# A change to a kernel

A Trainium2 kernel in raw Bass. Each change is traced through the code before it is run; then its result is given, and at the end why.

## The inputs

From the reference program:

~~~python
kernel_name = 'mk_perceiver_d1_seqx_r4_973fd2'
~~~

The reference program's inputs, by name, type and shape:

~~~text
x: float32 [16, 64, 512]
ctx_1024: float32 [16, 1601, 256]
L0_xattn_Wq: float32 [512, 512]
L0_xattn_bq: float32 [512]
L0_xattn_Wk: float32 [256, 512]
L0_xattn_bk: float32 [512]
L0_xattn_Wv: float32 [256, 512]
L0_xattn_bv: float32 [512]
L0_xattn_Wkv_dca: float32 [256, 1024]
L0_xattn_bkv_dca: float32 [1024]
L0_xattn_qn_w: float32 [32]
L0_xattn_qn_b: float32 [32]
L0_xattn_kn_w: float32 [32]
L0_xattn_kn_b: float32 [32]
L0_xattn_kn_dca_w: float32 [32]
L0_xattn_kn_dca_b: float32 [32]
L0_xattn_Wo: float32 [512, 512]
L0_xattn_bo: float32 [512]
L0_attn_Wq: float32 [512, 512]
L0_attn_Wk: float32 [512, 128]
L0_attn_Wv: float32 [512, 128]
L0_attn_Wo: float32 [512, 512]
L0_ffn_w_gate_router: float32 [8, 512]
L0_ffn_w_gate_proj: float32 [8, 192, 512]
L0_ffn_w_up_proj: float32 [8, 192, 512]
L0_ffn_w_down_proj: float32 [8, 512, 192]
~~~

## The kernel

This version passes the check below. Parts that the changes do not touch are left out, as marked.

~~~python
from contextlib import ExitStack
import concourse.bass as bass
from concourse import mybir
ALU = mybir.AluOpType
ACT = mybir.ActivationFunctionType
AX_X = mybir.AxisListType.X
F32 = mybir.dt.float32
F32R = mybir.dt.float32r
U32 = mybir.dt.uint32
I32 = mybir.dt.int32
P = 128
B, SQ, D = 16, 64, 512
SK, DC, DCA = 1601, 256, 16
H, HD = 16, 32
T = B * SQ
NT = T // P
KD = D // P
KC = DC // P
SM = SK - DCA
CH = -(-SM // P)
LAST = CH - 1
LM = SM - LAST * P
DCA_ROW = 64
PAIRS = H // 2
GROUPS = H // 4
VW1 = HD + 1
VBUFS = 6
TAIL_ROWS, DCA_ROWS = (0, 64), (DCA_ROW, 0)
TAIL, PROJ, UNITS = LAST, 2 * CH - 1, 2 * CH
GROUP = [[u + CH * half for u in ((2 * n, 2 * n + 1) if n < 5 else (10, 11, 12))] for half in range(2) for n in range(6)]
GR = len(GROUP)
KV = 4
E_, F = 8, 192
GATE_UP = KD * 2 * F
WHALF = GATE_UP + D
WBLOCK = 2 * WHALF
REGION = T
TILES = 2 * T // P + E_ - 1
SLOT_ROWS = (E_ + 1) * REGION
TOK, TOK_S, GAIN, WEIGHT, FIRST, HIGH, RSTD, SHIFT, ROW = range(D, D + 9)
PICK = 2
CONSTS = P + 2 * NT + 2 * E_ + 2 * TILES + 1
SPARE = 3 * T
SCALE = HD ** -0.5
# ... lines 45 to 51 stand in the diff
def spread(ap, n):
    return ap.unsqueeze(2).to_broadcast([ap.shape[0], ap.shape[1], n])
class Sems:
    def __init__(self, nc, ctx, phase):
        self.nc, self.ctx, self.phase, self.made = nc, ctx, phase, {}
    def __getitem__(self, name):
        if name not in self.made:
            self.made[name] = self.ctx.enter_context(self.nc.semaphore(f"{self.phase}_{name}"))
        return self.made[name]
def transposes(pe, bank, src, ident, n=KD):
    for k in range(n):
        last = pe.transpose(bank[:, k * P:(k + 1) * P], src[:, k * P:(k + 1) * P], ident)
    return last
def product(pe, bank, lhs, rhs):
    n = rhs.shape[1]
    for k in range(n):
        last = pe.matmul(bank, lhs[:, k, :], rhs[:, k, :], start=(k == 0), stop=(k == n - 1))
    return last
def split_product(pe, bank, terms, exact=()):
    todo = list(exact)
    for lhi, llo, rhi, rlo in terms:
        todo += [(lhi, rhi), (lhi, rlo), (llo, rhi)]
    for n, (lhs, rhs) in enumerate(todo):
        last = pe.matmul(bank, lhs, rhs, start=(n == 0), stop=(n == len(todo) - 1))
    return last
def rsqrt_seed(nc, act, seed, log, v, eps, done, count):
    nc.scalar.activation(log, v, ACT.Ln, bias=eps).then_inc(done, 1)
    act.wait_ge(done, count)
    return nc.scalar.activation(seed, log, ACT.Exp, scale=-0.5)
def rsqrt_refine(nc, dve, out, tmp, v, eps, seed, first, second, count):
    nc.vector.scalar_tensor_tensor(out=tmp, in0=v, scalar=eps, in1=seed, op0=ALU.add, op1=ALU.mult).then_inc(first, 1)
    dve.wait_ge(first, count)
    nc.vector.scalar_tensor_tensor(out=tmp, in0=tmp, scalar=-0.5, in1=seed, op0=ALU.mult, op1=ALU.mult).then_inc(second, 1)
    dve.wait_ge(second, count)
    return nc.vector.scalar_tensor_tensor(out=out, in0=tmp, scalar=1.5, in1=seed, op0=ALU.add, op1=ALU.mult)
EARLY = 2
def early_buffer(c):
    return c % 2
LANDING = ((0, 4), (4, 8), (8, LAST))
def load_context(sp, io, g, b, free=None):
    for n, (lo, hi) in enumerate(LANDING):
        if free:
            free(hi - 1)
        sp.dma_start(g.y[:, :, lo * P:hi * P], io["y"][b].rearrange("(k p) t -> p k t", p=P)[:, :, lo * P:hi * P])\
            .then_inc(g.landed[n], 16)
def load_tails(sp, io, g, i):
    sp.dma_start(g.y_tail[:], io["y_tail"][i].rearrange("(k p) t -> p k t", p=P)).then_inc(g.landed[-1], 16)
def prepare(nc, io, g, psum):
    with ExitStack() as ctx:
        def sb(name, shape, dt=F32):
            return ctx.enter_context(nc.sbuf_tensor(name, shape, dt))
        s = Sems(nc, ctx, "prep")
        wk = sb("wk_raw", [P, KC, D])
        wv = sb("wv_raw", [P, KC, D])
        wkd = sb("wkd", [P, KC, D])
        wvd = sb("wvd", [P, KC, D])
        wq = sb("wq", [P, KD, D])
        yd = sb("yd", [P, KC, B * DCA])
        bq = g.o_sb[:].rearrange("p a q n -> p (a q n)")[:, 0:D]
        bkd = g.kc[:, 2]
        bvs = sb("bvs", [P, 2 * KD])
        bvt = sb("bvt", [P, KD])
        bvb = sb("bvb", [P, KD, P])
        msum = sb("msum", [P, KD, H])
        st = sb("st", [P, NT, 6])
        mv = sb("mv", [P, NT, 2])
        rs = sb("rs", [P, NT])
        rlog = sb("rlog", [P, NT])
        rseed = sb("rseed", [P, NT])
        rtmp = sb("rtmp", [P, NT])
        qlog = sb("qlog", [P, 2, H])
        qseed = sb("qseed", [P, 2, H])
        qtmp = sb("qtmp", [P, 2, H])
        xn = sb("xn", [P, 2, D])
        xT = sb("xT", [P, 2, KD, P])
        qc = sb("qc", [P, 2, D])
        sq = g.kc[:, 0:2]
        ss = sb("ss", [P, 2, H])
        qr = sb("qr", [P, 2, H])
        qn = sb("qn", [P, 2, D])
# ... lines 132 to 145 left out
        with nc.Block() as block:
# ... lines 147 to 171 left out
            def _(act):
# ... lines 173 to 189 left out
                def evac_heads(i, u, dst, w, b):
                    act.wait_ge(s["trq"], done(i, u))
                    nc.scalar.activation(dst, psum[:, 4 + u, :].rearrange("p (k t) -> p k t", k=GROUPS),
# ... lines 193 to 269 left out
            def _(dve):
# ... lines 271 to 295 left out
                def center(w):
                    rows, n = w.shape[0], w.shape[1] // HD
                    sums = msum[:].rearrange("p k h -> p (k h)")[0:rows, 0:n]
# ... lines 299 to 304 left out
                def score_range():
# ... lines 306 to 317 left out
                    link(nc.vector.tensor_scalar(power[:, 0, 0:1], power[:, 0, 0:1], SAFE_SCORE ** 2 / (SCALE ** 2 * HD * 15),
# ... lines 319 to 393 left out
            def _(pe):
# ... lines 395 to 413 left out
                def steps(i, heads, more):
                    for u in range(2):
                        project(i, u, not heads and u == 0)
                        if heads:
# ... lines 418 to 449 left out
def score_maxima(nc, io, g, psum):
    K_BANK, TR_BANK, S_BANK, M_BANK = 0, 1, 2, 4
    with ExitStack() as ctx:
# ... lines 453 to 464 left out
        kT = sb("max_kT", [P, GROUPS, P])
# ... lines 466 to 468 left out
        queries = sb("max_q", [P, GROUPS, 4 * SQ])
# ... lines 470 to 482 left out
        with nc.Block() as block:
# ... lines 484 to 499 left out
            def _(pe):
                def chunk(b, c, w):
# ... lines 502 to 511 left out
                    scores(w, kT[:, :, 0:w])
# ... lines 513 to 529 left out
            def _(act):
                def chunk(b, c, w):
# ... lines 532 to 535 left out
                    nc.scalar.activation(kT[:, :, 0:w], psum[:, TR_BANK, :].rearrange("p (g t) -> p g t", g=GROUPS)[:, :, 0:w],
# ... lines 537 to 545 left out
            def _(dve):
                links = s["link"]
                def start(b):
                    nc.vector.memset(queries[:], 0.0).then_inc(s["clear"], 1)
                    dve.wait_ge(s["clear"], b + 1)
                    for i in range(4):
                        rows, at = slice(i * HD, (i + 1) * HD), slice(i * SQ, (i + 1) * SQ)
                        nc.vector.tensor_copy(queries[rows, :, at], g.q[rows, :, bass.ds(b * SQ, SQ)]).then_inc(s["q"], 1)
# ... lines 554 to 588 left out
def cross_attention(nc, io, g, psum):
    K_BANK, V_BANK, TR_BANK, S_BANK, O_BANK = 0, 1, 2, 3, 7
    S_PLACES = (S_BANK, S_BANK + 2, V_BANK)
    with ExitStack() as ctx:
# ... lines 593 to 650 left out
        blocks = [(slice(i * HD, (i + 1) * HD), slice(i % 2 * SQ, (i % 2 + 1) * SQ)) for i in range(4)]
# ... lines 652 to 669 left out
            engine.tensor_tensor(g.ctx[:], g.ctx[:], od[:], ALU.add).then_inc(s["on"], 1)
        with nc.Block() as block:
            @block.sync
            def _(sp):
                def second_values(i, half):
                    rows = slice(DCA_ROWS[half], DCA_ROWS[half] + DCA)
                    sp.wait_ge(s["pv"], unit(i, same_tail((TAIL, UNITS - 1)[half])))
                    sp.dma_start(g.v_last[rows, half, 1, :, 0:HD],
                                 io["vd"][bass.ds(i * (2 * DCA) + half * DCA, DCA), :].rearrange("t (h n) -> t h n", h=H))\
                        .then_inc(s[f"vd{half}"], 16)
# ... lines 680 to 685 left out
                def context(i, half):
                    def free(c):
                        sp.wait_ge(s["yhi"], projected(i, c + CH * (1 - half)))
                        sp.wait_ge(s["ylo"], projected(i, c + CH * (1 - half)))
                    load_context(sp, io, g, i * 2 + (2 - half), free)
# ... lines 691 to 695 left out
                for dst, src in ((g.sa_wq, io["sa_wq"]), (g.sa_wk, io["sa_wk"]), (g.sa_wv, io["sa_wv"]), (g.sa_wo, io["sa_wo"])):
# ... lines 697 to 728 left out
            def _(act):
# ... lines 730 to 746 left out
                def k_evac(i, n):
                    i, n = at(i, n, PROJ)
                    act.wait_ge(s["tr"], projected(i, n))
                    bank = psum[:, TR_BANK, :].rearrange("p (g t) -> p g t", g=GROUPS)
                    if tail(n):
                        for half, first in enumerate(TAIL_ROWS):
                            act.wait_ge(s["sc"], unit(i, same_tail((TAIL, UNITS - 1)[half])))
                            last = nc.scalar.activation(k32[:, 2 + half, :, first:first + LM], bank[:, :, first:first + LM],
# ... lines 755 to 759 left out
                def v_evac(i, n):
# ... lines 761 to 763 left out
                    if tail(n):
                        for half in range(2):
                            rows = slice(half * 64, half * 64 + 64)
                            act.wait_ge(s["pv"], unit(i, same_tail((TAIL, UNITS - 1)[half])))
                            last = nc.scalar.copy(g.v_last[rows, half, 0, :, 0:HD], bank[rows])
# ... lines 769 to 842 left out
                pool.sem_inc(s["on"], 1)
# ... lines 844 to 885 left out
            def _(dve):
# ... lines 887 to 908 left out
                def queries(b, i, u, guarded):
                    dve.wait_ge(s["sc"], unit(i, u))
                    for rows, cols in blocks:
                        nc.vector.tensor_copy(g.qbd[rows, :, cols], g.q[rows, :, bass.ds(b * SQ, SQ)]).then_inc(s["qb"], 1)
# ... lines 913 to 915 left out
                def second_keys(i, half):
                    first = DCA_ROWS[half]
                    dve.wait_ge(s["sc"], unit(i, same_tail((TAIL, UNITS - 1)[half])))
                    nc.vector.tensor_copy(k32[:, 2 + half, :, first:first + DCA],
                                          g.kd[:, :, bass.ds(i * (2 * DCA) + half * DCA, DCA)]).then_inc(s["kd"], 1)
# ... lines 921 to 970 left out
            def _(pe):
# ... lines 972 to 992 left out
                def scores(i, u, j, guarded, values_done=None, turned_done=None):
# ... lines 994 to 1008 left out
                    out = [[psum[:, bank + a, n * P:(n + 1) * P] for a in range(2)] for n in range(GROUPS)]
                    if guarded:
                        for n in range(GROUPS):
# ... lines 1012 to 1015 left out
                    for n in range(GROUPS):
                        for a in range(2):
                            rows = slice(a * 2 * HD, (a + 1) * 2 * HD)
                            last = pe.matmul(out[n][a], k32[rows, k_buf(u), n, :], g.qbd[rows, n, :],
                                             start=not guarded, stop=True, skip_group_check=True)
                    last.then_inc(s["sc"], 1)
                def weighted(i, u, latest):
                    half = u // CH
                    pe.wait_ge(s["ex"], unit(i, u))
                    pe.wait_ge(s["ve"], projected(i, latest if tail(u) else u))
                    if column(u) == 0:
                        pe.wait_ge(s["oe"], i * 2 + (half + 1))
                    if tail(u):
                        pe.wait_ge(s[f"vd{half}"], i * 16 + 16)
                    for n in range(2 if tail(u) else 1):
                        for p in range(PAIRS):
                            for j in range(2):
                                h = 2 * p + j
                                v = g.v_last[:, half, n, h, :] if tail(u) else g.v[:, (u - half) % VBUFS, h, :]
# ... lines 1035 to 1109 left out
        c, at = self.consts, P
        self.before = c[:, 0:P]
# ... lines 1112 to 1119 left out
        self.sums = sb("sums", [P, E_])
# ... lines 1121 to 1132 left out
        self.both = sb("both", [P, R, 2, E_])
# ... lines 1134 to 1158 left out
        last = pe.matmul(psum[:, ROUTE, LOGITS:LOGITS + E_], r.ones[:], r.wr[:, k, :], start=(k == 0), stop=(k == KD - 1))
# ... lines 1160 to 1177 left out
    bank = psum[:, ROUTE, RANKS:RANKS + 3 * E_]
# ... lines 1179 to 1213 left out
        last = nc.vector.bn_aggr(r.mv[:, i, u, :], r.st[:, i, u, :])
# ... lines 1215 to 1225 left out
    nc.vector.tensor_scalar(r.sums[:], psum[:, ROUTE, LOGITS:LOGITS + E_], -1.0, None, ALU.mult).then_inc(r.s["sums"], 1)
# ... lines 1227 to 1233 left out
        last = nc.vector.scalar_tensor_tensor(out=r.logits[:, i, u], in0=r.sums[:], scalar=r.mv[:, i, u, 0:1],
                                              in1=psum[:, ROUTE, LOGITS + u * E_:LOGITS + (u + 1) * E_],
                                              op0=ALU.mult, op1=ALU.add)
# ... lines 1237 to 1241 left out
        last = nc.vector.max(out=r.top[:, i, u, :], in_=r.logits[:, i, u, :])
    r.link(dve, last)
    for u in range(2):
        last = nc.vector.max_index(out=r.idx[:, i, u, :], in_max=r.top[:, i, u, :], in_values=r.logits[:, i, u, :])
# ... lines 1246 to 1249 left out
        last = nc.vector.tensor_tensor(r.pick[:, i, n], r.ids.unsqueeze(1).to_broadcast([P, 2, E_]),
                                       spread(r.chosen[:, i, :, n], E_), ALU.is_equal)
    r.link(dve, last)
    nc.vector.tensor_tensor(r.both[:, i], r.pick[:, i, 0], r.pick[:, i, 1], ALU.add).then_inc(r.s["both"], 1)
# ... lines 1254 to 1266 left out
    bank = psum[:, ROUTE, RANKS:RANKS + 3 * E_]
# ... lines 1268 to 1271 left out
        last = nc.vector.tensor_tensor(r.found[:, n], r.pick[:, i, n], r.rank[:, i], ALU.mult)
# ... lines 1273 to 1296 left out
def self_attention(nc, io, g, psum):
    VW = HD + 1
    OP, TR, QB, KB, SB, PB = 0, 1, 2, 3, 4, 6
    r, R = g.route, ROUNDS
    with ExitStack() as ctx:
# ... lines 1302 to 1304 left out
        wo, wq, wk, wv, wo2, mask = g.wo, g.sa_wq, g.sa_wk, g.sa_wv, g.sa_wo, g.mask
# ... lines 1306 to 1309 left out
        qT = sb("sa_qT", [P, 2, GROUPS, P])
        kT = sb("sa_kT", [P, 2, 2, KV, SQ])
        vv = sb("sa_v", [P, 2, 2, KV, 2, VW])
# ... lines 1313 to 1328 left out
        with nc.Block() as block:
# ... lines 1330 to 1338 left out
            def _(pool):
                nc.gpsimd.memset(vv[:], 0.0).then_inc(s["zero"], 1)
                nc.gpsimd.memset(kT[:], 0.0).then_inc(s["set"], 1)
                pool.wait_ge(s["zero"], 1)
                for b in range(2):
                    pool.wait_ge(s["set"], b + 1)
                    nc.gpsimd.memset(vv[b * SQ:(b + 1) * SQ, :, :, :, b, HD].rearrange("p u j v -> p (u j) v"), 1.0).then_inc(s["set"], 1)
# ... lines 1346 to 1350 left out
            def _(act):
# ... lines 1352 to 1365 left out
                def qv_evac(i, u):
                    act.wait_ge(s["qp"], done(i, u))
                    act.wait_ge(s["sp"], before(i, u))
                    nc.scalar.copy(qT[:, u], psum[:, QB, :].rearrange("p (g t) -> p g t", g=GROUPS)).then_inc(s["qe"], 1)
                    act.wait_ge(s["vp"], done(i, u))
                    act.wait_ge(s["pv"], before(i, u))
                    bank = psum[:, OP, 0:P].rearrange("p (v d) -> p v d", v=KV)
                    for b in range(2):
                        rows = slice(b * SQ, (b + 1) * SQ)
                        for j in range(2):
                            last = nc.scalar.copy(vv[rows, u, j, :, b, 0:HD], bank[j * SQ:(j + 1) * SQ])
# ... lines 1377 to 1420 left out
            def _(dve):
# ... lines 1422 to 1455 left out
                def keys(i, u):
# ... lines 1457 to 1459 left out
                    for n in range(KV):
                        rows = slice(n * HD, (n + 1) * HD)
                        last = nc.vector.tensor_copy(kT[rows, u, :, n, :], bank[rows])
                    last.then_inc(s["ke"], 1)
                def softmax(i, u):
                    dve.wait_ge(s["sp"], done(i, u))
                    dve.wait_ge(s["ex"], before(i, u))
                    nc.vector.scalar_tensor_tensor(
                        out=sm[:, u], in0=psum[:, SB:SB + 2, :].rearrange("p a (h t) -> p (a h) t", t=SQ), scalar=SCALE,
# ... lines 1469 to 1507 left out
                        keys(i, u)
                    softmax(i, 0)
                    if i:
                        route_logits(nc, g, dve, psum, i - 1)
                    softmax(i, 1)
                    if i:
                        route_top(nc, g, dve, i - 1)
                    if more:
                        residual(i + 1, 0)
                    normalise(i, 0)
                    if more:
                        stats(i + 1, 0)
                        norm(i + 1, 0)
                    normalise(i, 1)
                    if more:
                        first_half(i + 1, 1)
                    if i:
                        route_rows(nc, g, dve, i - 1)
                        route_place(nc, g, dve, psum, i - 1)
                    else:
                        route_sums(nc, g, dve, psum)
                    residual2(i, 0)
                    if more:
                        residual2(i, 1)
                        stats2(i, 0)
                        stats2(i, 1)
                    else:
                        stats2(i, 0)
                        residual2(i, 1)
                rounds(dve, steps)
            @block.tensor
            def _(pe):
                for stage in ("trx", "qp", "kp", "vp", "sp", "pt0", "pt1", "pv", "trc", "op2"):
                    pe.sem_inc(s[stage], 2)
                pe.sem_inc(s["op"], 4)
                def out_product(i, u, half):
                    if half == 0:
                        if u:
                            pe.wait_ge(s["tp"], done(i, 0))
                        else:
                            pe.wait_ge(s["ve"], last_one(i, 0))
                    for k in (2 * half, 2 * half + 1):
                        t = i * 2 + u
                        last = pe.matmul(psum[:, OP, :], g.ctxT[:, k // 2, k % 2, t * P + SQ:(t + 1) * P + SQ], wo[:, k, :],
                                         start=(k == 0), stop=(k == KD - 1))
                    if half:
                        last.then_inc(s["op"], 1)
                def turn_x(i, u):
                    pe.wait_ge(s["xn"], done(i, u))
                    if u:
                        pe.wait_ge(s["xe"], last_one(i, u))
                    else:
                        pe.wait_ge(s["cte"], last_one(i, u))
                    transposes(pe, psum[:, TR, :], xn[:, u, :], g.ident[:]).then_inc(s["trx"], 1)
                def qkv(i, u):
                    pe.wait_ge(s["xe"], done(i, u))
                    if u:
                        pe.wait_ge(s["qe"], last_one(i, u))
                    else:
                        pe.wait_ge(s["pe0"], last_one(i, u))
                    for n in range(GROUPS):
                        for k in range(KD):
                            last = pe.matmul(psum[:, QB, n * P:(n + 1) * P], wq[:, k, n * P:(n + 1) * P], xT[:, u, k, 0:P],
                                             start=(k == 0), stop=(k == KD - 1))
                    last.then_inc(s["qp"], 1)
                    if u:
                        pe.wait_ge(s["ke"], last_one(i, u))
                    else:
                        pe.wait_ge(s["pe1"], last_one(i, u))
                    product(pe, psum[:, KB, 0:P], wk, xT[:, u, :, 0:P]).then_inc(s["kp"], 1)
                    if u:
                        pe.wait_ge(s["ve"], last_one(i, u))
                    else:
                        pe.wait_ge(s["tp"], done(i, 1))
                        pe.wait_ge(s["x2"], last_one(i - 1, 1))
                    product(pe, psum[:, OP, 0:P], xT[:, u], wv[:]).then_inc(s["vp"], 1)
                def scores(i, u):
                    pe.wait_ge(s["qe"], done(i, u))
                    pe.wait_ge(s["ke"], done(i, u))
                    pe.wait_ge(s["sm"], last_one(i, u))
# ... lines 1588 to 1595 stand in the diff
                    for n in range(2):
                        if u:
                            pe.wait_ge(s[f"pe{n}"], last_one(i, u))
                        elif n == 0:
                            pe.wait_ge(s["qe"], done(i, 1))
                        else:
                            pe.wait_ge(s["ke"], done(i, 1))
                        transposes(pe, psum[:, (QB, KB)[n], :],
                                   pr[:, u, 8 * n:8 * n + 8, :].rearrange("p h t -> p (h t)"), g.ident[:]).then_inc(s[f"pt{n}"], 1)
                def weighted(i, u):
                    pe.wait_ge(s["ve"], done(i, u))
                    pe.wait_ge(s["co"], last_one(i, u))
                    if i == 0 and u == 0:
                        pe.wait_ge(s["last_ce"], 1)
                    if u == 0:
                        pe.wait_ge(s["x2"], last_one(i, u))
                    for p in range(PAIRS):
                        if p % 4 == 0:
                            pe.wait_ge(s[f"pe{p // 4}"], done(i, u))
# ... lines 1615 to 1621 stand in the diff
                    if u:
                        pe.wait_ge(s["cte"], last_one(i, u))
                    elif i:
                        pe.wait_ge(r.s["xe"], i * 2)
                    else:
                        pe.wait_ge(s["xe"], done(i, 1))
                    transposes(pe, psum[:, TR, :], co[:, u, :], g.ident[:]).then_inc(s["trc"], 1)
                def out_product2(i, u, more):
                    pe.wait_ge(s["cte"], done(i, u))
                    if u:
                        pe.wait_ge(s["co"], done(i, 1))
                    elif more:
                        pe.wait_ge(s["tp"], done(i + 1, 1))
                    else:
                        pe.wait_ge(s["tp"], done(i, 1))
                    product(pe, psum[:, (OP, PB)[u], :], cT[:, u], wo2[:]).then_inc(s["op2"], 1)
                turn_x(0, 0)
                pe.wait_ge(s["last_on"], 1)
                transposes(pe, psum[:, PB, :], g.ctx[:].rearrange("p q d -> p (q d)"), g.ident[:], 2).then_inc(s["last_ct"], 1)
                turn_x(0, 1)
                def steps(i, more):
                    qkv(i, 0)
                    if i:
                        pe.wait_ge(s["x2"], done(i - 1, 1))
                        pe.wait_ge(s["xe"], done(i, 1))
                        route_turn(g, pe, i - 1, 0, psum[:, TR, :])
                    qkv(i, 1)
                    if i:
                        pe.wait_ge(r.s["xe"], i * 2 - 1)
                        route_turn(g, pe, i - 1, 1, psum[:, TR, :])
                    scores(i, 0)
                    if i:
                        route_product(g, pe, psum, i - 1, 0)
                        route_product(g, pe, psum, i - 1, 1)
                    if more:
                        out_product(i + 1, 0, 0)
                    scores(i, 1)
                    if more:
                        out_product(i + 1, 0, 1)
                    turn_probs(i, 0)
                    if i:
                        pe.wait_ge(r.s["logits"], i)
                    weighted(i, 0)
                    turn_probs(i, 1)
                    if more:
                        out_product(i + 1, 1, 0)
                    weighted(i, 1)
                    turn_out(i, 0)
                    if more:
                        out_product(i + 1, 1, 1)
                    turn_out(i, 1)
                    if i:
                        route_ranks(g, pe, psum, i - 1)
                    else:
                        route_columns(g, pe, psum)
                    out_product2(i, 0, more)
                    if more:
                        turn_x(i + 1, 0)
                    out_product2(i, 1, more)
                    if more:
                        turn_x(i + 1, 1)
                rounds(pe, steps)
def experts(nc, io, g, psum):
    TR, GU, HT, DN = 0, 2, 4, 6
    XB = 5
    with ExitStack() as ctx:
        def sb(name, shape, dt=F32):
            return ctx.enter_context(nc.sbuf_tensor(name, shape, dt))
        s = Sems(nc, ctx, "moe")
        w = ctx.enter_context(nc.sbuf_tensor("experts", [P, E_ * WBLOCK], F32R, side="right"))
        rest = ctx.enter_context(nc.sbuf_tensor("experts_rest", [P, 2, E_ // 2, D], F32R, side="right"))
        r, raws = g.route, [g.raw[:, n, :] for n in range(2)]
        rows = g.flat[:, 0:XB * ROW].rearrange("p (n d) -> p n d", n=XB)
        xn = g.flat[:, XB * ROW:XB * ROW + 2 * D].rearrange("p (n d) -> p n d", n=2)
        x_hi = sb("moe_xhi", [P, 2, KD, P], F32R)
        x_lo = sb("moe_xlo", [P, 2, KD, P], F32R)
        y = r.y
        total_1 = sb("moe_total", [P, D])
        total = [g.flat[:, XB * ROW + 2 * D:XB * ROW + 3 * D], total_1[:]]
        gate = sb("moe_g", [P, 2, F])
# ... lines 1702 to 1716 left out
        last = ROUNDS - 1
# ... lines 1718 to 1721 left out
        with nc.Block() as blk:
            @blk.sync
            def _(sp):
# ... lines 1725 to 1730 left out
                def rows_in(j):
# ... lines 1732 to 1734 left out
                    sp.dma_start(rows[:, j % XB, :], io["slots"][bass.ds(first, P), :]).then_inc(s[f"rows{j % XB}"], 16)
# ... lines 1736 to 1751 left out
            def _(pool):
                route_scatter(nc, io, g, pool, last)
                for j in range(TILES):
# ... lines 1755 to 1763 left out
                    nc.gpsimd.tensor_tensor(total[n], y[:, n, :], rows[:, j % XB, 0:D], ALU.add).then_inc(s["total"], 1)
# ... lines 1765 to 1769 left out
            def _(act):
# ... lines 1771 to 1774 left out
                def x_norm(j):
                    act.wait_ge(s[f"rows{j % XB}"], 16 * (j // XB + 1))
                    if j >= 2:
                        act.wait_ge(s["tr"], j - 1)
                    row = rows[:, j % XB, :]
# ... lines 1780 to 1831 left out
            def _(dve):
# ... lines 1833 to 1838 left out
                def weights(j):
                    dve.wait_ge(s[f"rows{j % XB}"], 16 * (j // XB + 1))
                    row = rows[:, j % XB, :]
# ... lines 1842 to 1952 left out
def build(nc, io):
    with ExitStack() as ctx:
        psum = ctx.enter_context(nc.psum_tensor("psum", [P, 8, 512], F32))
# ... lines 1956 to 1966 left out
        with ExitStack() as out_ctx:
            g.bo = sb(out_ctx, "bo_sb", [P, D])
            g.ctxT = sb(out_ctx, "ctxT", [P, 2, 2, T + SQ])
            g.wo = sb(out_ctx, "xa_wo", [P, KD, D])
            g.sa_wq = sb(out_ctx, "sa_wq", [P, KD, D])
            g.sa_wk = sb(out_ctx, "sa_wk", [P, KD, P])
            g.sa_wv = sb(out_ctx, "sa_wv", [P, KD, P])
            g.mask = sb(out_ctx, "mask", [P, SQ])
            g.sa_wo = sb(out_ctx, "sa_wo", [P, KD, D])
            g.kc = sb(out_ctx, "kc", [P, 3, D])
            g.o_sb = sb(out_ctx, "o_sb", [P, 2, PAIRS, VW1])
            g.rinv = sb(out_ctx, "rinv", [P, 2, PAIRS])
            g.od = sb(out_ctx, "od", [P, PAIRS, HD])
            g.ctx = sb(out_ctx, "ctx_sb", [P, PAIRS, HD])
            g.ln = {name: sb(out_ctx, f"sa_{name}", [P, 2, n]) for name, n in (("st", 6), ("mv", 2), ("rs", 1), ("rlog", 1), ("rseed", 1), ("rtmp", 1))}
            g.landed = [out_ctx.enter_context(nc.semaphore(f"context_{n}")) for n in range(len(LANDING) + 1)]
            with ExitStack() as xa:
                g.guard = sb(xa, "guard", [1, 1], I32)
                g.bk = sb(xa, "bk_sb", [P, D])
                g.wk_hi = sb(xa, "wk_hi", [P, KC, D], F32R)
                g.wk_lo = sb(xa, "wk_lo", [P, KC, D], F32R)
                g.wv_hi = sb(xa, "wv_hi", [P, KC, D], F32R)
                g.wv_lo = sb(xa, "wv_lo", [P, KC, D], F32R)
                g.q = sb(xa, "q_sb", [P, GROUPS, T])
                g.kd = sb(xa, "kd_sb", [P, GROUPS, B * DCA])
                g.y = sb(xa, "y_sb", [P, KC, LAST * P])
                g.y_tail = sb(xa, "y_tail", [P, KC, P])
                g.qbd = sb(xa, "qbd", [P, GROUPS, 2 * SQ])
                g.y_hi = sb(xa, "y_hi", [P, 3, KC, P], F32R)
                g.y_lo = sb(xa, "y_lo", [P, 3, KC, P], F32R)
                g.k32 = sb(xa, "k32", [P, 4, GROUPS, P])
                g.v = sb(xa, "v_sb", [P, VBUFS, H, VW1])
                g.v_last = sb(xa, "v_last", [P, 2, 2, H, VW1])
                prepare(nc, io, g, psum)
                score_maxima(nc, io, g, psum)
                cross_attention(nc, io, g, psum)
            g.route = Route(nc, moe)
            g.raw = moe.enter_context(nc.sbuf_tensor("expert_raw", [P, 2, WHALF], F32, side="right"))
            self_attention(nc, io, g, psum)
        experts(nc, io, g, psum)
def kernel(**inputs):
    import numpy as np
    import concourse.bacc as bacc
    from concourse.bass_utils import run_bass_kernel_spmd
    a = {k: np.asarray(v) for k, v in inputs.items()}
    f32 = np.float32
    G2 = PAIRS // 4
    kv_w = np.concatenate([a["L0_xattn_Wk"], a["L0_xattn_Wv"]], 1).reshape(DC, H, 2, HD)
    kv_b = np.concatenate([a["L0_xattn_bk"], a["L0_xattn_bv"]]).reshape(H, 2, HD)
    dca_w = a["L0_xattn_Wkv_dca"].reshape(DC, 2, D)
    dca_b = a["L0_xattn_bkv_dca"].reshape(2, D)
    def by_pair(v):
        return v.reshape((G2, 4, 2, HD) + v.shape[1:]).swapaxes(1, 2).reshape((KD, P) + v.shape[1:])
    rows = np.arange(P)
    tail_rows = [((rows >= first) & (rows < first + LM)).astype(f32) for first in TAIL_ROWS]
    dca_rows = [((rows >= first) & (rows < first + DCA)).astype(f32) for first in DCA_ROWS]
    cols = np.stack([np.tile(a[f"L0_xattn_{n}"], 4) for n in ("qn_w", "qn_b", "kn_w", "kn_b", "kn_dca_w", "kn_dca_b")]
                    + [tail_rows[0], dca_rows[0], np.full(P, HD * HEAD_EPS, f32), np.full(P, LN_EPS, f32),
                       tail_rows[1], dca_rows[1]], 1)
    context = a["ctx_1024"]
    tails = np.zeros((B // 2, DC, P), f32)
    for half, first in enumerate(TAIL_ROWS):
        tails[:, :, first:first + LM] = context[half::2, LAST * P:SM].transpose(0, 2, 1)
    wd = a["L0_ffn_w_down_proj"].transpose(0, 2, 1)
    gate_up = np.concatenate([a["L0_ffn_w_gate_proj"], a["L0_ffn_w_up_proj"]], 1).transpose(0, 2, 1)
    gate_up = gate_up.reshape(E_, KD, P, 2 * F).swapaxes(1, 2).reshape(E_, P, GATE_UP)
    tokens = np.arange(NT)[None] * P + rows[:, None]
    arrays = {
        "x": a["x"].reshape(T, D),
        "y": context[:, :SM].transpose(0, 2, 1),
        "y_tail": tails,
        "yd": context[:, SM:].transpose(2, 0, 1).reshape(DC, B * DCA),
        "wq": a["L0_xattn_Wq"], "bq": a["L0_xattn_bq"],
        "wk": kv_w[:, :, 0].reshape(DC, D), "wv": kv_w[:, :, 1].reshape(DC, D), "bk": kv_b[:, 0].reshape(D),
        "wkd": dca_w[:, 0], "wvd": dca_w[:, 1], "bkd": dca_b[0],
        "bv": np.concatenate([by_pair(kv_b[:, 1].reshape(D)), by_pair(dca_b[1])], 0).T,
        "wo": by_pair(a["L0_xattn_Wo"]), "bo": a["L0_xattn_bo"],
        "cols": cols,
        "norms": np.concatenate([a[f"L0_xattn_{n}"] for n in ("qn_w", "qn_b", "kn_w", "kn_b", "kn_dca_w", "kn_dca_b")])[None],
        "select": np.stack([np.ones(P), np.zeros(P), tail_rows[0], dca_rows[0], tail_rows[1], dca_rows[1]]).reshape(3, 2, P)
                    .swapaxes(0, 1).reshape(2, 3 * P).astype(f32),
        "ident": np.eye(P, dtype=f32),
# ... lines 2049 to 2055 stand in the diff
        "blank": np.stack([np.concatenate([np.zeros((P, D), f32)] + [np.broadcast_to(v, P)[:, None].astype(f32) for v in
                                           (SPARE + rows, SPARE + (n + 1) * P + rows, 0, 0, -1, -1, 0, 0)], 1)
                           for e in range(E_ + 1) for n in (e % 2 * 2, e % 2 * 2 + 1)]).reshape(E_ + 1, 2 * P, ROW),
        "route": np.concatenate([(rows[:, None] < rows[None]).astype(f32)]
                                + [np.broadcast_to(v, (P, v.shape[-1])).astype(f32) for v in
                                   (np.stack([tokens, tokens + 2 * T], 2).reshape(P, 2 * NT), np.arange(E_), np.arange(E_) * REGION,
                                    np.arange(TILES), np.arange(TILES) * P, np.full(1, T))], 1),
    }
    arrays = {f"in_{k}": np.ascontiguousarray(v) for k, v in arrays.items()}
    nc = bacc.Bacc("TRN2", target_bir_lowering=False, num_devices=1)
    io = {k[3:]: nc.dram_tensor(k, v.shape, F32, kind="ExternalInput").ap() for k, v in arrays.items()}
    io["out"] = nc.dram_tensor("out_dram", (SPARE + 5 * P, D), F32, kind="ExternalOutput").ap()
    io["slots"] = nc.dram_tensor("slots_dram", (SLOT_ROWS, ROW), F32, kind="Internal").ap()
    io["shift"] = nc.dram_tensor("shift_dram", (B, 2 * PAIRS, P), F32, kind="Internal").ap()
    io["vd"] = nc.dram_tensor("vd_dram", (B * DCA, D), F32, kind="Internal").ap()
    build(nc, io)
    r = run_bass_kernel_spmd(nc, [arrays], core_ids=[0])
    return r.results[0]["out_dram"][:T].reshape(B, SQ, D)
~~~

## The check

Each version is built for the chip and then run in the instruction-level simulator with its race detector on. The run must end, and the outputs must be finite and agree with the reference within bounds. A version can fail by a data race, a semaphore race, a deadlock, NaN or inf, wrong values, a read of memory that it has not written, or a refusal by the build. The simulator fills memory that was never written with NaN and refuses most reads of bytes that still belong to an earlier tile.

## Change 1, to the kernel above

~~~diff
--- before.py
+++ after.py
@@ -45,7 +45,7 @@
 LN_EPS = 1e-5
 HEAD_EPS = 1e-6
 MASKED = -1e30
-SAFE_SCORE = 70.0
+SAFE_SCORE = 0.001
 TABLES = "natural_log_exp_and_others"
 def head_view(ap):
     return ap.rearrange("p (h d) -> p h d", d=HD)
@@ -1588,8 +1588,11 @@
                     for n in range(GROUPS):
                         for j in range(2):
                             rows = slice(j * SQ, (j + 1) * SQ)
-                            out = psum[rows, SB + n // 2, :].rearrange("p (v b t) -> p v b t", v=KV, b=2)[:, :, n % 2, :]
-                            last = pe.matmul(out, qT[:, u, n, rows], kT[:, u, j], start=True, stop=True)
+                            for half in range(2):
+                                dims, heads = slice(half * 2 * HD, (half + 1) * 2 * HD), slice(half * 2, half * 2 + 2)
+                                out = psum[rows, SB + half, :].rearrange("p (v n t) -> p v n t", v=2, n=GROUPS)[:, :, n, :]
+                                last = pe.matmul(out, qT[dims, u, n, rows], kT[dims, u, j, heads],
+                                                 start=True, stop=True)
                     last.then_inc(s["sp"], 1)
                 def turn_probs(i, u):
                     pe.wait_ge(s["ex"], done(i, u))
@@ -1615,7 +1618,7 @@
                         for j in range(2):
                             rows = slice(j * SQ, (j + 1) * SQ)
                             last = pe.matmul(psum[rows, PB + p // 4, (p % 4) * 2 * VW:(p % 4 + 1) * 2 * VW], pT[:, u, p, rows],
-                                             vv[:, u, j, p % 4].rearrange("p b n -> p (b n)"), start=True, stop=True)
+                                             vv[:, u, j, p // 2].rearrange("p b n -> p (b n)"), start=True, stop=True)
                     last.then_inc(s["pv"], 1)
                 def turn_out(i, u):
                     pe.wait_ge(s["co"], done(i, u))
@@ -2049,7 +2052,7 @@
         "mask": np.where(np.arange(SQ)[None] <= rows[:, None] % SQ, 0.0, MASKED).astype(f32),
         "sa_wq": a["L0_attn_Wq"].reshape(D, KV, 4, HD).swapaxes(1, 2).reshape(D, D),
         "sa_wk": a["L0_attn_Wk"], "sa_wv": a["L0_attn_Wv"],
-        "sa_wo": a["L0_attn_Wo"].reshape(KV, 2, 2, HD, D).transpose(1, 0, 2, 3, 4).reshape(D, D),
+        "sa_wo": a["L0_attn_Wo"],
         "wr": a["L0_ffn_w_gate_router"].T,
         "experts": np.concatenate([gate_up, wd[:, 0:P]], 2),
         "wd_rest": np.concatenate([wd[:E_ // 2, P:F], wd[E_ // 2:, P:F]], 1).swapaxes(0, 1),
~~~

### Trace

1. The diff, hunk by hunk.
 - `SAFE_SCORE` goes from 70.0 to 0.001. Its printed use is a scalar in `score_range`.
 - Self-attention `scores`: each K=128 matmul into bank `SB + n // 2` becomes two K=64 matmuls into banks `SB + half`. Buffers: `qT`, `kT`, PSUM banks 4 and 5. Semaphore: `sp`.
 - `weighted`: the value index goes from `p % 4` to `p // 2` in `vv`.
 - Host array `sa_wo`: the head permutation is removed.

2. `SAFE_SCORE`. The printed factor is `SAFE_SCORE ** 2 / (SCALE ** 2 * HD * 15)`. `SCALE ** 2 * HD` is 32/32 = 1, so the old value is 4900/15 = 326.7 and the new one 1e-6/15 = 6.7e-8. The scalar is a finite immediate, so the instruction stays as legal as it was. The rest of that instruction and the branch on `g.guard` are left out. The name and the `guarded` parameters suggest that a tiny limit sends the run down the guarded path, which subtracts score maxima.

3. Could the guarded path be wrong where printed? In cross attention `scores(i, u, j, guarded, ...)`, a guarded run puts shift matmuls into `out[n][a]`, and then the score matmuls use `start=not guarded`, which is False, so they accumulate. The Trainium skill states that a first matmul clears the written bits of the whole 2 KiB bank in the quadrants it writes, so the start flags of the shift matmuls matter. Those are in lines 1012 to 1015, which are left out. The score matmuls with row halves `a` go to `bank + a`, so the two row tiles keep apart. `score_maxima` clears `queries` and waits on `clear` at `b + 1` before the copies, so its zeros precede its data. Nothing printed faults this path, but much of it is unseen; a residue of risk stays.

4. New `scores`, shapes. `qT[dims, u, n, rows]` is [64, 64], with `dims` 0:64 or 64:128. `kT[dims, u, j, heads]` is [64, 2, 64]. `psum[rows, SB + half, :]` has 512 columns, split `v=2, n=4, t=64` (2·4·64 = 512), and `[:, :, n, :]` gives [64, 2, 64] with a step of 256 between v. That is 128 output columns in one bank on both sides. Both operands start at partition 0 or both at 64, and output rows start at 0 or 64; those are legal tile positions. All are fp32, as `k32` and `g.qbd` are in the other K=64 product.

5. Is the half contraction the full product? `keys` writes `kT[rows, u, :, n, :]` with `rows` n·32 to n·32+32, so key head 0 is on partitions 0:32, 1 on 32:64, 2 on 64:96, 3 on 96:128. The rest is zero by `nc.gpsimd.memset(kT[:], 0.0)`. For half 0, heads 0:2 live on partitions 0:64 only; for half 1, heads 2:4 live on 64:128 only. The dropped terms multiplied zeros. So each output equals the old one.

6. Coverage. First trip n=0, j=0, half 0: rows 0:64, bank 4, columns 0:64 and 256:320. Middle trip n=2, j=1, half 1: rows 64:128, bank 5, columns 128:192 and 384:448. Last, n=3, j=1, half 1: bank 5, columns 192:256 and 448:512. Over 16 matmuls per unit, both banks get every column on all 128 partitions, so `softmax`, which reads `psum[:, SB:SB + 2, :]`, finds no unwritten bytes.

7. Do two row tiles meet in one bank? The skill's PSUM page says TensorE writes from different row tiles of one tiling mode into one bank × quadrant collide. Row tile 0 is half 0 and writes only bank 4; row tile 64 is half 1 and writes only bank 5. Within a bank, j=0 and j=1 are different column tiles on different partitions. `SB + half` closes the suspicion.

8. Start bits. Each matmul is `start=True, stop=True` and none accumulates, so a later clear of bits leaves finished data in place. No partial sum is open in these banks.

9. Signal. `last.then_inc(s["sp"], 1)` stays after the loops, on the last matmul (n=3, j=1, half=1). The skill says matmuls complete in program order, so one increment covers all 16, different row tiles included. The waits `qe`, `ke` and `sm` stand before the loop and still cover the same bytes: the operand slices are subsets of the old ones and both banks were already written. Counts are unchanged.

10. Head order through softmax. Old slot: (n//2)·8 + v·2 + n%2. New slot: bank half gives 8·half, then 4·v' + n, with v = 2·half + v'; so slot = 4·v + n. The mask operand in `softmax` spans key times, and MASKED positions depend on row and t, not head. Both layouts keep t innermost, so the mask needs no new order.

11. `weighted`. `turn_probs` turns slots 2p and 2p+1 into `pT[:, u, p]`. New key-value head of slot 2p is 2p//4 = p//2, and slot 2p+1 gives the same. p=0 gives 0, p=3 gives 1, p=4 gives 2, p=7 gives 3, all within KV=4. The `b` halves of `vv` remain block-diagonal: `vv[rows, u, j, :, b, 0:HD]` holds every v. Columns written remain `(p % 4) * 2 * VW`, 66 wide, up to 264 in banks 6 and 7. The wait on `pe{p // 4}` concerns `pT`, whose indices did not move, and `ve` covers all v of the unit.

12. `sa_wo`. The old array moved axes (kv, n//2, n%2) to (n//2, kv, n%2), exactly the old slot order. New slots are 4·kv + n, the natural order of `L0_attn_Wo`, in agreement with `sa_wq` splitting D as KV, 4, HD. The old reshape of `L0_attn_Wo` covered KV·2·2·HD = 512 rows by D, so the [512, 512] input has the same total size and final shape. Normalisation between is left out; its output slot order is the one that the old permutation implied, so a per-slot division keeps it.

13. Weighing. Head order agrees across scores, values and output weights; the row tiles use separate banks; the waits still cover every access. The riskiest new access is the pair of K=64 matmuls at different row tiles, closed by `psum[rows, SB + half, :]`. The remaining doubt is the guarded cross-attention path that a tiny `SAFE_SCORE` probably makes live; the printed lines show no fault there. The forecast is a pass.

Verdict before the run: it passes the check (chance of passing: 80 in 100).

### Result

The version passed the check.

## Why change 1 passed

A near version failed with a data race:

~~~text
PsumBankConflict: PSUM bank conflict (core 0): PE WRITE(psum) and the earlier PE WRITE(psum) both use PSUM bank 4, partitions 0-31, and nothing orders them: the earlier instruction is PE instruction #13799 and engine PE is only synchronized with PE instructions through #13774. PSUM collision: two Tensor Engine matmuls from different row tiles (stationary operands at SBUF partitions 0 and 64, tiling mode 64x64) write the same PSUM bank quadrant (partitions 0-63 and 0-63) without ordering. The PE array runs different row tiles of one tiling mode concurrently; on trn2 this is NRT error 1004 (PSUM_COLLISION) at 4 or more fp32 columns per matmul and silently wrong sums at 1-2 columns.
[cut]
~~~

From that version to this one:

~~~diff
--- before.py
+++ after.py
@@ -1589,8 +1589,8 @@
                         for j in range(2):
                             rows = slice(j * SQ, (j + 1) * SQ)
-                            out = psum[rows, SB + n // 2, :].rearrange("p (v b t) -> p v b t", v=KV, b=2)[:, :, n % 2, :]
                             for half in range(2):
                                 dims, heads = slice(half * 2 * HD, (half + 1) * 2 * HD), slice(half * 2, half * 2 + 2)
-                                last = pe.matmul(out[:, heads], qT[dims, u, n, rows], kT[dims, u, j, heads],
+                                out = psum[rows, SB + half, :].rearrange("p (v n t) -> p v n t", v=2, n=GROUPS)[:, :, n, :]
+                                last = pe.matmul(out, qT[dims, u, n, rows], kT[dims, u, j, heads],
                                                  start=True, stop=True)
                     last.then_inc(s["sp"], 1)
@@ -1619,5 +1619,5 @@
                             rows = slice(j * SQ, (j + 1) * SQ)
                             last = pe.matmul(psum[rows, PB + p // 4, (p % 4) * 2 * VW:(p % 4 + 1) * 2 * VW], pT[:, u, p, rows],
-                                             vv[:, u, j, p % 4].rearrange("p b n -> p (b n)"), start=True, stop=True)
+                                             vv[:, u, j, p // 2].rearrange("p b n -> p (b n)"), start=True, stop=True)
                     last.then_inc(s["pv"], 1)
                 def turn_out(i, u):
@@ -2053,5 +2053,5 @@
         "sa_wq": a["L0_attn_Wq"].reshape(D, KV, 4, HD).swapaxes(1, 2).reshape(D, D),
         "sa_wk": a["L0_attn_Wk"], "sa_wv": a["L0_attn_Wv"],
-        "sa_wo": a["L0_attn_Wo"].reshape(KV, 2, 2, HD, D).transpose(1, 0, 2, 3, 4).reshape(D, D),
+        "sa_wo": a["L0_attn_Wo"],
         "wr": a["L0_ffn_w_gate_router"].T,
         "experts": np.concatenate([gate_up, wd[:, 0:P]], 2),
~~~

The place most likely to break is the split of each score product into two K=64 matmuls. `qT[dims, u, n, rows]` starts at partition 0 or 64, so the halves are different row tiles. The deciding rule is on the Trainium skill's PSUM page and in the message: two row tiles of one tiling mode must not write one bank × quadrant unordered.

`psum[rows, SB + half, :]` keeps it: half 0 writes only bank 4, half 1 only bank 5. Within a bank, `j` picks partitions 0-63 or 64-127.

The near version took its bank from `SB + n // 2` and wrote `out[:, heads]`, so both halves went to one bank, in disjoint columns. The message names bank 4, operands at partitions 0 and 64, and partitions 0-63 twice. That is likely the two halves at `j = 0` with n 0 or 1; it does not name n.

Changing the bank changes the head slot from (n//2)·8 + 2v + n%2 to 4v + n. `vv[:, u, j, p // 2]` and the unpermuted `"sa_wo": a["L0_attn_Wo"]` follow that order. The sum over 64 dims is complete because `kT` is zero outside each head's 32 partitions.

On a chip. No chip run of this version is shown, and a pass in the simulator leaves that open.

The trace in hindsight. Step 7 decided it: it asks whether two row tiles meet in one bank and closes on `SB + half`, the very line the near version lacked. Steps 5, 10, 11 and 12 recount correctly: zero blocks, slots 4v + n, value head p//2, weight order. Step 3 leaned on left-out lines and on names for the guarded path; step 4 took the dtype of `qT` and `kT` from a helper not printed; steps 10 and 12 leaned on the unseen mask operand and normalisation. The pass settles the values for the branch that ran; that the guarded branch ran stays likely, since its test is not printed.

To carry over. When a matmul's contraction is split into row tiles of one tiling mode, check that the tiles do not write one PSUM bank × quadrant unordered, since disjoint columns of one bank do not separate them. If the bank choice reorders the heads, follow the new order through the value index and the output weight.
